# A change to a kernel

A Trainium2 kernel in raw Bass. Each change is traced through the code before it is run; then its result is given, and at the end why.

## The inputs

From the reference program:

~~~python
kernel_name = 'mk_seq_postln_d1_jaxref_r4_d93ed7'
~~~

The reference program's inputs, by name, type and shape:

~~~text
L0_attn_x: float32 [2, 2048, 256]
L0_attn_w_dw: float32 [256, 3]
L0_attn_w_pw: float32 [256, 256]
L0_attn_w_qkv: float32 [768, 256]
L0_attn_w_o: float32 [256, 256]
L0_attn_w_gate: float32 [256, 256]
L0_attn_b_gate: float32 [256]
L0_attn_ln_g: float32 [256]
L0_attn_ln_b: float32 [256]
L0_attn_w_moe_gate: float32 [4, 256]
L0_attn_w1: float32 [4, 1024, 256]
L0_attn_b1: float32 [4, 1024]
L0_attn_w2: float32 [4, 256, 1024]
L0_attn_b2: float32 [4, 256]
L0_ffn_W_router: float32 [256, 8]
L0_ffn_b_router: float32 [8]
L0_ffn_W1: float32 [8, 256, 1024]
L0_ffn_b1: float32 [8, 1024]
L0_ffn_W2: float32 [8, 1024, 256]
L0_ffn_b2: float32 [8, 256]
~~~

## The kernel

This version passes the check below. Parts that the changes do not touch are left out, as marked.

~~~python
from contextlib import ExitStack
import numpy as np
import concourse.bass as bass
from concourse import mybir
ALU = mybir.AluOpType
ACT = mybir.ActivationFunctionType
AX = mybir.AxisListType
F32 = mybir.dt.float32
F16 = mybir.dt.float16
U32 = mybir.dt.uint32
I32 = mybir.dt.int32
P = 128
B, T, D = 2, 2048, 256
NTOK = B * T
KD = D // P
CH = P
NCH = NTOK // CH
BLK = 512
CPB = BLK // CH
# ... lines 20 to 25 stand in the diff
E2 = 8
W1C, W2C = KD * FF, FC * D
WC = W1C + W2C
TILE = 256
CAP = NTOK + 2 * TILE
LEAST = 2 * NTOK // TILE
MOST = LEAST + E2
SCALE = 256.0
INV = 1.0 / SCALE
NR = 8
NG = NCH // NR
EPS = 1e-5
# ... lines 38 to 51 stand in the diff
R_PE = ["xt", "rl", "rk"]
R_POOL = ["veps", "rstd", "keepx", "sent"]
def build(nc, x, xT, small, wdw, rows, moe1, moe1_b, moe2, moe2_b, b2rows, rope, masks, out):
    nc.disable_value_cache = True
    with ExitStack() as ctx:
        def sb(name, shape, dt=F32):
            return ctx.enter_context(nc.sbuf_tensor(name, shape, dt))
# ... lines 59 to 65 left out
        small_hi, small_lo = sb("small_hi", [P, SMALL], F16), sb("small_lo", [P, SMALL], F16)
        w_hi, w_lo = sb("w_hi", [P, E1, WC], F16), sb("w_lo", [P, E1, WC], F16)
# ... lines 68 to 76 left out
        b2_row = sb("b2_row", [P, (E1 + E2) * D], F16)
        rope_s = sb("rope_s", [P, T // CH, 2, DH])
        masks_s = sb("masks_s", [P, masks.shape[1]])
        MO = {}
        o = 0
        for name, n in (("ident", P), ("causal", P), ("block", H // 2 * HE), ("even", 1), ("odd", 1),
                        ("keep", NCH + 1), ("new", NCH + 1), ("iota8", E2), ("base", E2)):
# ... lines 84 to 89 stand in the diff
        px5 = sb("px5", [P, D])
        zeros = px5
        xall = sb("xall", [P, NCH, D])
        xTb = sb("xTb", [P, 2, KD, BLK + 2])
        yT = sb("yT", [P, KD, CH])
        y_hi, y_lo = sb("y_hi", [P, KD, CH], F16), sb("y_lo", [P, KD, CH], F16)
        x2T = sb("x2T", [P, KD, CH + 1])
        x2_hi, x2_lo = sb("x2_hi", [P, KD, CH], F16), sb("x2_lo", [P, KD, CH], F16)
        dT, d_hi, d_lo = yT, y_hi, y_lo
        vext = sb("vext", [P, H, HE])
        x2tok = sb("x2tok", [P, D])
        gz, gt = sb("gz", [P, D]), sb("gt", [P, D])
# ... lines 102 to 110 stand in the diff
        a_hi, a_lo = sb("a_hi", [P, KD, CH], F16), sb("a_lo", [P, KD, CH], F16)
        g2, x3 = gz, sb("x3", [P, D])
        bn, mv, rstd = sb("bn", [P, 6]), sb("mv", [P, 2]), sb("rstd", [P, 1])
        h0 = sb("h0", [P, D])
        hT_hi, hT_lo = sb("hT_hi", [P, 2, KD, BLK], F16), sb("hT_lo", [P, 2, KD, BLK], F16)
        gm, gn, ge, gs, gr = sb("gm", [P, 1]), sb("gn", [P, 1]), sb("ge", [P, E1]), sb("gs", [P, 1]), sb("gr", [P, 1])
# ... lines 117 to 119 left out
        h_hi, h_lo = sb("h_hi", [P, 4, BLK], F16), sb("h_lo", [P, 4, BLK], F16)
        pbn, pmv, prstd = sb("pbn", [P, 6]), sb("pmv", [P, 2]), sb("prstd", [P, 1])
        px_hi, px_lo = sb("px_hi", [P, KD, CH], F16), sb("px_lo", [P, KD, CH], F16)
# ... lines 123 to 125 left out
        m1, m2, m12 = sb("m1", [P, E2]), sb("m2", [P, E2]), sb("m12", [P, E2], F16)
# ... lines 127 to 151 left out
        A = [ps(f"A{i}") for i in range(4)]
# ... lines 153 to 163 left out
        cst = sem("cst")
        b2_act, b2_dve = sem("b2_act"), sem("b2_dve")
        fdve, fact, fpe = sem("fdve"), sem("fact"), sem("fpe")
        tdve, tact, tpe, tpool = sem("tdve"), sem("tact"), sem("tpe"), sem("tpool")
# ... lines 168 to 180 left out
        def at(steps, q, name):
            if steps in (R_DVE, R_ACT, R_PE, R_POOL):
                q = q + 1
            return q * len(steps) + (steps.index(name) + 1)
        def before_chunk(eng, q, *waits, wait=None):
            for s, steps, name in waits:
                if not (isinstance(q, int) and q == 0):
                    wait(s, at(steps, q - 1, name)) if wait else eng.wait_ge(s, at(steps, q - 1, name))
# ... lines 189 to 194 left out
        def _(sp):
# ... lines 196 to 202 left out
            def load_xT(n):
                nb = n if n < NBLK else 0
# ... lines 205 to 260 left out
        def _(pe):
# ... lines 262 to 264 left out
            mm = nc.tensor.matmul
            def three(outp, wl, xl, first=True, last=True):
                n = len(wl[0])
                for k in range(n):
                    for i, (a, b) in enumerate(((0, 0), (0, 1), (1, 0))):
                        ins = mm(outp, wl[a][k], xl[b][k], start=first and k == 0 and i == 0,
                                 stop=last and k == n - 1 and i == 2, skip_group_check=True)
                return ins
            def ks(t, off=0, n=None):
                return [t[:, k, off:off + n] if n else t[:, k, :] for k in range(KD)]
            def front_pw(q):
                pe.wait_ge(fact, at(F_ACT, q, "yhi"))
                pe.wait_ge(fdve, at(F_DVE, q, "ylo"))
                before_chunk(pe, q, (tdve, T_DVE, "kvt"))
                for eh in range(KD):
                    ins = three(A[1][:, eh * P:(eh + 1) * P],
                                [ks(cols(small_hi, PW, D), eh * P, P), ks(cols(small_lo, PW, D), eh * P, P)],
                                [ks(y_hi), ks(y_lo)])
                ins.then_inc(fpe, 1)
            def front_qkv(q):
                pe.wait_ge(fact, at(F_ACT, q, "dhi"))
                pe.wait_ge(fdve, at(F_DVE, q, "dlo"))
                before_chunk(pe, q, (tact, T_ACT, "ahi"), (tdve, T_DVE, "alo"))
# ... lines 288 to 291 left out
                three(A[2][:, D:2 * D], [ks(d_hi), ks(d_lo)],
                      [ks(cols(small_hi, WG, D)), ks(cols(small_lo, WG, D))]).then_inc(fpe, 1)
                before_chunk(pe, q, (tdve, T_DVE, "attn"))
                if not (isinstance(q, int) and q <= 8):
                    pe.wait_ge(rdve, at(R_DVE, q - 9, "cnt"))
                for k in range(KD):
# ... lines 298 to 316 stand in the diff
                for half in range(KD):
                    o = half * H // 2 * HE
# ... lines 319 to 325 stand in the diff
                    ins = mm(A[1][:, half * H // 2 * HE:(half + 1) * H // 2 * HE], phi[:, D + half * P:D + (half + 1) * P],
                             vext[:, half * H // 2:(half + 1) * H // 2, :], start=True, stop=True, skip_group_check=True)
                ins.then_inc(tpe, 1)
            def at_(q):
                pe.wait_ge(tdve, at(T_DVE, q, "attn"))
                for k in range(KD):
                    ins = nc.tensor.transpose(A[2][:, k * P:(k + 1) * P], attn[:, k * P:(k + 1) * P], ident)
                ins.then_inc(tpe, 1)
            def wo(q):
                pe.wait_ge(tact, at(T_ACT, q, "ahi"))
                pe.wait_ge(tdve, at(T_DVE, q, "alo"))
                three(A[3][:, 0:D], [ks(a_hi), ks(a_lo)],
                      [ks(cols(small_hi, WO, D)), ks(cols(small_lo, WO, D))]).then_inc(tpe, 1)
            def ht(q):
                pe.wait_ge(tpool, at(T_POOL, q, "hb"))
                for k in range(KD):
                    ins = nc.tensor.transpose(A[3][:, D + k * P:D + (k + 1) * P], h0[:, k * P:(k + 1) * P], ident)
                ins.then_inc(tpe, 1)
            def lg(q, b, j):
                pe.wait_ge(tact, at(T_ACT, q, "hhi"))
                pe.wait_ge(tdve, at(T_DVE, q, "hlo"))
                s = b % 2
                three(A[3][:, 0:E1], [[t[:, s, k, j * P:(j + 1) * P] for k in range(KD)] for t in (hT_hi, hT_lo)],
                      [ks(cols(small_hi, MG, E1)), ks(cols(small_lo, MG, E1))]).then_inc(tpe, 1)
            def g1(b, n, i):
                e, c, s = n // FC, n % FC, b % 2
                u = i * E1 * FC + n
                if n == 0:
                    pe.wait_ge(tact, at(T_ACT, i * CPB + CPB - 1, "hhi"))
                    pe.wait_ge(tdve, at(T_DVE, i * CPB + CPB - 1, "hlo"))
# ... lines 356 to 361 left out
            def g2_(n, i):
# ... lines 363 to 366 left out
                if c == 0:
# ... lines 368 to 370 left out
                    for t in range(CPB):
                        mm(Yb[t // 2][:, (t % 2) * D:(t % 2 + 1) * D], ones[:, :], b2_row[:, e * D:(e + 1) * D],
                           start=t % 2 == 0, stop=False, skip_group_check=True)
                for t in range(CPB):
                    w = [t2[:, e, W1C + c * D:W1C + (c + 1) * D] for t2 in (w_hi, w_lo)]
                    ins = three(Yb[t // 2][:, (t % 2) * D:(t % 2 + 1) * D],
                                [[h_hi[:, s, t * P:(t + 1) * P]], [h_lo[:, s, t * P:(t + 1) * P]]],
                                [[w[0]], [w[1]]], first=False, last=c == FC - 1)
                ins.then_inc(g2_done, 1)
            def post_xt(p):
                pe.wait_ge(rdve, at(R_DVE, p, "x5"))
                before_chunk(pe, p, (rdve, R_DVE, "cnt"))
                for k in range(KD):
                    ins = nc.tensor.transpose(A[0][:, k * P:(k + 1) * P], px5[:, k * P:(k + 1) * P], ident)
                ins.then_inc(rpe, 1)
# ... lines 386 to 390 left out
            def post_rk(p):
                pe.wait_ge(rdve, at(R_DVE, p, "m12"))
                mm(A[0][:, 2 * D - 2 * E2:2 * D - E2], before[:, :], m12[:, :], start=True, stop=True, skip_group_check=True)
                mm(A[0][:, 2 * D - E2:2 * D], ones[:, :], m12[:, :], start=True, stop=True, skip_group_check=True)\
                    .then_inc(rpe, 1)
            def step(b, i, j, ffn=True, att=True, post=True):
# ... lines 397 to 403 stand in the diff
                        if c == 4: wo(q)
                    if post:
                        p = (i - 1) * CPB + j
                        if c == 4: post_xt(p)
                        if c == 5: post_rl(p)
                        if c == 6: post_rk(p)
                    if att:
                        if c == 6: ht(q); front_qkv(q + 1)
# ... lines 412 to 424 stand in the diff
            for j in range(CPB):
                step(-1, -1, j, ffn=False, post=False)
            for j in range(CPB):
                step(0, 0, j, post=False)
            with pe.Fori(0, (NBLK - 2) // 2) as i:
                for b in (1, 2):
                    for j in range(CPB):
                        step(b, 2 * i + b, j)
            pe.wait_ge(fact, at(F_ACT, NCH, "gt"))
            for j in range(CPB):
                step(NBLK - 1, NBLK - 1, j, att=False)
            for n in (2, 1):
                g2_(E1 * FC - n, NBLK - 1)
            for j in range(CPB):
                step(NBLK, NBLK, j, ffn=False, att=False)
            def transposes(g):
# ... lines 441 to 443 left out
                for s in range(2):
                    for k in range(KD):
                        ins = nc.tensor.transpose(A[0][:, k * TILE + s * P:k * TILE + (s + 1) * P],
                                                  xin[:, s, k * P:(k + 1) * P], ident)
                ins.then_inc(xt_done, 1)
            transposes(0)
            with pe.Fori(0, E2 // 2) as ep:
                for s in range(2):
# ... lines 452 to 456 left out
                    with pe.Fori(0, nt) as t:
# ... lines 458 to 460 left out
                        for n in range(FC + 4):
# ... lines 462 to 469 left out
                            if n >= 4:
# ... lines 471 to 479 left out
                                for r in range(2):
                                    ins = three(Yb[0][:, r * D:(r + 1) * D],
# ... lines 482 to 485 left out
        def _(dve):
# ... lines 487 to 490 left out
            def split_lo(out_, in_, hi, scale=1.0):
                return V.scalar_tensor_tensor(out=out_, in0=in_, scalar=scale, in1=hi, op0=ALU.mult, op1=ALU.subtract)
            def front_conv(q, b, j, i):
                xt = xTb[:, b % 2]
                if j == 0:
                    dve.wait_ge(l_xT, 16 * (i + 1))
                before_chunk(dve, q, (fact, F_ACT, "dhi"), (fdve, F_DVE, "dlo"))
                for tap in range(3):
                    for k in range(KD):
                        src, w = xt[:, k, j * CH + tap:j * CH + tap + CH], wdw_s[:, k * 3 + tap:k * 3 + tap + 1]
                        if tap == 0:
                            V.tensor_scalar(yT[:, k, :], src, w, None, ALU.mult).then_inc(fdve, 1)
                        else:
                            dve.wait_ge(fdve, at(F_DVE, q, f"conv{tap - 1}{'ab'[k]}"))
                            V.scalar_tensor_tensor(out=yT[:, k, :], in0=src, scalar=w, in1=yT[:, k, :],
                                                   op0=ALU.mult, op1=ALU.add).then_inc(fdve, 1)
                dve.wait_ge(fact, at(F_ACT, q, "yhi"))
                dve.wait_ge(fdve, at(F_DVE, q, "conv2b"))
                before_chunk(dve, q, (fpe, F_PE, "gate"))
                split_lo(y_lo[:, :, :], yT[:, :, :], y_hi[:, :, :]).then_inc(fdve, 1)
            def front_x2(q, b, j):
                xt = xTb[:, b % 2]
                before_chunk(dve, q, (fpe, F_PE, "x2t"), (fact, F_ACT, "x2hi"), (fdve, F_DVE, "delta"))
                if isinstance(q, int) and q == 0:
                    V.memset(x2T[:, :, 0:1], 0.0).then_inc(fdve, 1)
                else:
                    V.tensor_scalar(x2T[:, :, 0:1], x2T[:, :, CH:CH + 1], MO["keep"][:, bass.ds(q, 1)], None,
                                    ALU.mult).then_inc(fdve, 1)
                dve.wait_ge(fpe, at(F_PE, q, "pw"))
                dve.wait_ge(fdve, at(F_DVE, q, "halo"))
                V.scalar_tensor_tensor(out=x2T[:, :, 1:CH + 1], in0=A[1][:, 0:D].rearrange("p (k n) -> p k n", k=KD),
                                       scalar=INV, in1=xt[:, :, 2 + j * CH:2 + j * CH + CH],
                                       op0=ALU.mult, op1=ALU.add).then_inc(fdve, 1)
                dve.wait_ge(fdve, at(F_DVE, q, "x2"))
                V.scalar_tensor_tensor(out=x2T[:, :, 0:1], in0=x2T[:, :, 1:2], scalar=MO["new"][:, bass.ds(q, 1)],
                                       in1=x2T[:, :, 0:1], op0=ALU.mult, op1=ALU.add).then_inc(fdve, 1)
                dve.wait_ge(fdve, at(F_DVE, q, "first"))
                V.tensor_tensor(dT[:, :, :], x2T[:, :, 1:CH + 1], x2T[:, :, 0:CH], ALU.subtract).then_inc(fdve, 1)
                dve.wait_ge(fact, at(F_ACT, q, "x2hi"))
                before_chunk(dve, q, (fpe, F_PE, "v"))
                split_lo(x2_lo[:, :, :], x2T[:, :, 1:CH + 1], x2_hi[:, :, :]).then_inc(fdve, 1)
                dve.wait_ge(fact, at(F_ACT, q, "dhi"))
                dve.wait_ge(fdve, at(F_DVE, q, "delta"))
                split_lo(d_lo[:, :, :], dT[:, :, :], d_hi[:, :, :]).then_inc(fdve, 1)
            def front_phi(q, c):
                cos = rope_s[:, bass.ds(c, 1), 0, :].broadcast_to([P, 2 * H, DH])
                sin = rope_s[:, bass.ds(c, 1), 1, :].broadcast_to([P, 2 * H, DH])
                qk = A[1][:, :].rearrange("p (h d) -> p h d", d=DH)
                dve.wait_ge(fpe, at(F_PE, q, "qk"))
                before_chunk(dve, q, (fdve, F_DVE, "phi"), (tpe, T_PE, "at"))
                V.tensor_tensor(r1[:, :].rearrange("p (h d) -> p h d", d=DH), qk, cos, ALU.mult).then_inc(fdve, 1)
                r2v = r2[:, :].rearrange("p (h d) -> p h d", d=DH)
                V.tensor_tensor(r2v[:, :, 0:DH:2], qk[:, :, 1:DH:2], sin[:, :, 0:DH:2], ALU.mult).then_inc(fdve, 1)
                V.tensor_tensor(r2v[:, :, 1:DH:2], qk[:, :, 0:DH:2], sin[:, :, 1:DH:2], ALU.mult).then_inc(fdve, 1)
                dve.wait_ge(fdve, at(F_DVE, q, "rot_sin_b"))
                V.tensor_tensor(rq[:, :], r1[:, :], r2[:, :], ALU.add).then_inc(fdve, 1)
                dve.wait_ge(fdve, at(F_DVE, q, "rot"))
                V.tensor_scalar(phm[:, :], rq[:, :], 0.0, None, ALU.min).then_inc(fdve, 1)
            def front_phi2(q):
                dve.wait_ge(fact, at(F_ACT, q, "vext"))
                before_chunk(dve, q, (fact, F_ACT, "gt"), (tdve, T_DVE, "x3"))
                V.scalar_tensor_tensor(out=gz[:, :], in0=A[2][:, D:2 * D], scalar=INV, in1=rows_s[:, 0:D],
                                       op0=ALU.mult, op1=ALU.add).then_inc(fdve, 1)
                dve.wait_ge(fact, at(F_ACT, q, "phiexp"))
# ... lines 555 to 565 stand in the diff
            def tail_mask(q):
                dve.wait_ge(tpe, at(T_PE, q, "score"))
                before_chunk(dve, q, (tpe, T_PE, "av"))
                for j in range(4):
                    V.tensor_tensor(sm[:, j, :, :], A[j][:, :].rearrange("p (m n) -> p m n", m=4),
                                    causal.unsqueeze(1).broadcast_to([P, 4, CH]), ALU.mult).then_inc(tdve, 1)
            def tail_attn(q):
                o = A[0][:, 0:H * HE].rearrange("p (h e) -> p h e", e=HE)
                dve.wait_ge(tpe, at(T_PE, q, "av"))
                before_chunk(dve, q, (tdve, T_DVE, "attn"), (tpe, T_PE, "at"))
                V.tensor_scalar(den[:, :].unsqueeze(2), o[:, :, DH:HE], 1e-6, None, ALU.add).then_inc(tdve, 1)
                dve.wait_ge(tdve, at(T_DVE, q, "den"))
                V.reciprocal(rden[:, :], den[:, :]).then_inc(tdve, 1)
                dve.wait_ge(tdve, at(T_DVE, q, "rden"))
                V.tensor_tensor(attn[:, :].rearrange("p (h d) -> p h d", d=DH), o[:, :, 0:DH],
                                rden[:, :].unsqueeze(2).broadcast_to([P, H, DH]), ALU.mult).then_inc(tdve, 1)
                dve.wait_ge(tpe, at(T_PE, q, "kv"))
                V.tensor_tensor(kvt[:, :, :], A[1][:, 0:H * HE].rearrange("p (k n) -> p k n", k=KD),
                                MO["block"].unsqueeze(1).broadcast_to([P, KD, H // 2 * HE]), ALU.mult).then_inc(tdve, 1)
                dve.wait_ge(tdve, at(T_DVE, q, "kvt"))
                V.tensor_tensor(state[:, :, :], state[:, :, :], kvt[:, :, :], ALU.add).then_inc(tdve, 1)
            def tail_alo(q):
                dve.wait_ge(tact, at(T_ACT, q, "ahi"))
                before_chunk(dve, q, (tpe, T_PE, "wo"))
                split_lo(a_lo[:, :, :], A[2][:, 0:D].rearrange("p (k n) -> p k n", k=KD), a_hi[:, :, :]).then_inc(tdve, 1)
            def norm(sem_, steps, q, bn_, mv_, src, names):
                V.bn_stats(bn_[:, :], src).then_inc(sem_, 1)
# ... lines 593 to 595 left out
            def tail_x3(q):
                dve.wait_ge(tpe, at(T_PE, q, "wo"))
                dve.wait_ge(fact, at(F_ACT, q, "gt"))
                V.scalar_tensor_tensor(out=g2[:, :], in0=gt[:, :], scalar=1.0, in1=A[3][:, 0:D],
                                       op0=ALU.add, op1=ALU.mult).then_inc(tdve, 1)
                dve.wait_ge(tdve, at(T_DVE, q, "g2"))
                dve.wait_ge(fact, at(F_ACT, q, "x2tok"))
                before_chunk(dve, q, (tpool, T_POOL, "rstd"))
                V.scalar_tensor_tensor(out=x3[:, :], in0=g2[:, :], scalar=0.5 * INV, in1=x2tok[:, :],
                                       op0=ALU.mult, op1=ALU.add).then_inc(tdve, 1)
                dve.wait_ge(tdve, at(T_DVE, q, "x3"))
                norm(tdve, T_DVE, q, bn, mv, x3[:, :], ("bn",))
            def tail_h0(q):
                dve.wait_ge(tpool, at(T_POOL, q, "rstd"))
                dve.wait_ge(tdve, at(T_DVE, q, "aggr"))
                before_chunk(dve, q, (tpe, T_PE, "ht"))
                V.tensor_scalar(h0[:, :], x3[:, :], mv[:, 0:1], rstd[:, 0:1], ALU.subtract, ALU.mult).then_inc(tdve, 1)
            def tail_hlo(q, b, j):
                dve.wait_ge(tact, at(T_ACT, q, "hhi"))
                split_lo(hT_lo[:, b % 2, :, j * CH:(j + 1) * CH], A[3][:, D:2 * D].rearrange("p (k n) -> p k n", k=KD),
                         hT_hi[:, b % 2, :, j * CH:(j + 1) * CH]).then_inc(tdve, 1)
            def tail_gmax(q):
                dve.wait_ge(tpe, at(T_PE, q, "lg"))
                before_chunk(dve, q, (tdve, T_DVE, "gw"), (tact, T_ACT, "gexp"))
                V.tensor_reduce(gm[:, :], A[3][:, 0:E1], AX.X, ALU.max).then_inc(tdve, 1)
                dve.wait_ge(tdve, at(T_DVE, q, "gmax"))
                V.tensor_scalar(gn[:, :], gm[:, :], -INV, None, ALU.mult).then_inc(tdve, 1)
            def tail_gate(q, b, j):
                dve.wait_ge(tact, at(T_ACT, q, "gexp"))
# ... lines 625 to 637 left out
            def comb(e, b, i):
                dve.wait_ge(g2_done, (i * E1 + e + 1) * FC)
                for t in range(CPB):
# ... lines 641 to 646 left out
                    V.scalar_tensor_tensor(out=a, in0=Yb[t // 2][:, (t % 2) * D:(t % 2 + 1) * D],
                                           scalar=gw[:, b % 2, t, e:e + 1], in1=a,
                                           op0=ALU.mult, op1=ALU.add).then_inc(comb_done, 1)
# ... lines 650 to 653 left out
            def post_x5(p, b, j):
                dve.wait_ge(rpool, at(R_POOL, p, "rstd"))
                dve.wait_ge(rdve, at(R_DVE, p, "aggr"))
                before_chunk(dve, p, (rpe, R_PE, "xt"), (rpool, R_POOL, "sent"))
                V.tensor_scalar(px5[:, :], acc[:, b % 2, j, :],
                                pmv[:, 0:1], prstd[:, 0:1], ALU.subtract, ALU.mult).then_inc(rdve, 1)
            def post_xlo(p):
                dve.wait_ge(ract, at(R_ACT, p, "xhi"))
                before_chunk(dve, p, (rpe, R_PE, "rl"))
                split_lo(px_lo[:, :, :], A[0][:, 0:D].rearrange("p (k n) -> p k n", k=KD), px_hi[:, :, :]).then_inc(rdve, 1)
            def post_route(p):
                dve.wait_ge(rpe, at(R_PE, p, "rl"))
                before_chunk(dve, p, (rdve, R_DVE, "pos"))
                V.scalar_tensor_tensor(out=plg[:, :], in0=A[0][:, D:D + E2], scalar=INV, in1=rows_s[:, 3 * D:3 * D + E2],
                                       op0=ALU.mult, op1=ALU.add).then_inc(rdve, 1)
# ... lines 669 to 676 left out
                V.tensor_scalar(m1[:, :], MO["iota8"], topi[:, 0:1], None, ALU.is_equal).then_inc(rdve, 1)
                V.tensor_scalar(m2[:, :], MO["iota8"], topi[:, 1:2], None, ALU.is_equal).then_inc(rdve, 1)
                dve.wait_ge(rdve, at(R_DVE, p, "m2"))
                before_chunk(dve, p, (rpe, R_PE, "rk"))
                V.tensor_tensor(m12[:, :], m1[:, :], m2[:, :], ALU.add).then_inc(rdve, 1)
            def post_rank(p):
                dve.wait_ge(rpe, at(R_PE, p, "rk"))
                before_chunk(dve, p, (rdve, R_DVE, "cnt"))
                V.tensor_tensor(rank[:, :], A[0][:, 2 * D - 2 * E2:2 * D - E2], count[:, :], ALU.add).then_inc(rdve, 1)
                dve.wait_ge(rdve, at(R_DVE, p, "rank"))
                for n, m in enumerate((m1, m2)):
                    V.tensor_tensor_reduce(junk[:, n, :], m[:, :], rank[:, :], 1.0, 0.0, ALU.mult, ALU.add,
# ... lines 689 to 693 left out
            def step(b, i, j, ffn=True, att=True, post=True, w_split=False):
                q = (i + 1) * CPB + j
                nb, nj = b + 1 + (j == CPB - 1), (j + 1) % CPB
                p = (i - 1) * CPB + j
                for c in range(FC):
                    if ffn and c == 2:
                        if j > 0:
                            comb(j - 1, b, i)
# ... lines 702 to 708 stand in the diff
                        if c == 4: tail_x3(q)
                        if c == 5: tail_h0(q)
                    if post:
                        if c == 2: post_norm(p, b - 1, j, i - 1)
                        if c == 3: post_x5(p, b - 1, j)
                        if c == 4: post_xlo(p)
                        if c == 5: post_route(p)
                        if c == 6: post_rank(p)
                    if att:
                        if c == 6: tail_hlo(q, b + 1, j); front_phi(q + 1, row_chunk(q + 1))
                        if c == 7: tail_gmax(q); front_phi2(q + 1); tail_gate(q, b + 1, j)
                    if w_split:
                        if c == 1: split_half_lo(2 * j)
# ... lines 722 to 727 stand in the diff
            V.memset(mhalf[:, :], -0.5).then_inc(cst, 1)
# ... lines 729 to 738 stand in the diff
                split_lo(small_lo[:, n * W1C:n * W1C + w], stage[:, n, 0:w], small_hi[:, n * W1C:n * W1C + w], SCALE)\
                    .then_inc(small_split, 1)
            nb = (E1 + E2) * D
            dve.wait_ge(b2_act, 1)
            split_lo(b2_l, b2_f[:, 0:nb], b2_h, SCALE).then_inc(b2_dve, 1)
            dve.wait_ge(b2_dve, 1)
            V.tensor_scalar(b2_h, b2_h, b2_f[:, nb:nb + 1], None, ALU.mult).then_inc(b2_dve, 1)
            dve.wait_ge(b2_dve, 2)
            V.scalar_tensor_tensor(out=b2_row[0:2, :], in0=b2_l, scalar=b2_f[:, nb + 1:nb + 2], in1=b2_h,
                                   op0=ALU.mult, op1=ALU.add).then_inc(b2_dve, 1)
            front_conv(0, 0, 0, 0)
# ... lines 750 to 755 stand in the diff
                step(0, 0, j, post=False)
            dve.wait_ge(z_done, 16 * E2)
            with dve.Fori(0, (NBLK - 2) // 2) as i:
                for b in (1, 2):
                    for j in range(CPB):
                        step(b, 2 * i + b, j)
            for j in range(CPB):
                step(NBLK - 1, NBLK - 1, j, att=False)
            comb(E1 - 1, NBLK - 1, NBLK - 1)
            for j in range(CPB):
                step(NBLK, NBLK, j, ffn=False, att=False)
            chain = [0]
            def link(ins):
                chain[0] += 1
                ins.then_inc(cnt_chain, 1)
                dve.wait_ge(cnt_chain, chain[0])
            dve.wait_ge(rdve, at(R_DVE, NCH - 1, "pos"))
            link(V.tensor_tensor(cf[:, :], count[:, :], MO["base"], ALU.subtract))
# ... lines 774 to 783 left out
            link(V.tensor_scalar(shift[:, :], tabf[:, E2:2 * E2], float(TILE), None, ALU.mult))
# ... lines 785 to 817 left out
            def sums(i):
                for r in range(NR):
# ... lines 820 to 822 left out
                    for a in range(2):
                        V.scalar_tensor_tensor(out=xr, in0=rows8[:, r, a, :], scalar=wt[:, a, bass.ds(n, 1)], in1=xr,
                                               op0=ALU.mult, op1=ALU.add).then_inc(sum_done, 1)
# ... lines 826 to 830 left out
            def norms(i, g):
                for r in range(NR):
                    n = i * NR + r
                    V.tensor_scalar(fin[:, g, r, :], xall[:, bass.ds(n, 1), :].rearrange("p a d -> p (a d)"),
                                    fmv[:, r, 0:1], frs[:, r:r + 1], ALU.subtract, ALU.mult).then_inc(normed, 1)
# ... lines 836 to 842 left out
        def _(act):
# ... lines 844 to 846 left out
            def copy(out_, in_, scale=1.0):
                return S.activation(out_, in_, ACT.Copy, scale=scale)
            def front_yhi(q):
                act.wait_ge(fdve, at(F_DVE, q, "conv2b"))
                before_chunk(act, q, (fpe, F_PE, "gate"), (fdve, F_DVE, "dlo"))
                copy(y_hi[:, :, :], yT[:, :, :]).then_inc(fact, 1)
            def front_x2(q):
                act.wait_ge(fdve, at(F_DVE, q, "x2"))
                before_chunk(act, q, (fpe, F_PE, "gate"))
                copy(x2_hi[:, :, :], x2T[:, :, 1:CH + 1]).then_inc(fact, 1)
                act.wait_ge(fdve, at(F_DVE, q, "delta"))
                copy(d_hi[:, :, :], dT[:, :, :]).then_inc(fact, 1)
            def front_evac(q):
                act.wait_ge(fpe, at(F_PE, q, "x2t"))
                before_chunk(act, q, (tpe, T_PE, "kv"), (tdve, T_DVE, "x3"))
                copy(vext[:, :, 0:DH], A[2][:, 0:D].rearrange("p (h d) -> p h d", d=DH), INV).then_inc(fact, 1)
                copy(x2tok[:, :], A[0][:, D:2 * D]).then_inc(fact, 1)
            def front_exp(q):
                act.wait_ge(fdve, at(F_DVE, q, "phimin"))
                before_chunk(act, q, (fdve, F_DVE, "phi"))
                S.activation(phe[:, :], phm[:, :], ACT.Exp).then_inc(fact, 1)
            def front_gt(q):
# ... lines 869 to 879 stand in the diff
                copy(a_hi[:, :, :], A[2][:, 0:D].rearrange("p (k n) -> p k n", k=KD)).then_inc(tact, 1)
            def tail_hhi(q, b, j):
                act.wait_ge(tpe, at(T_PE, q, "ht"))
                copy(hT_hi[:, b % 2, :, j * CH:(j + 1) * CH],
                     A[3][:, D:2 * D].rearrange("p (k n) -> p k n", k=KD)).then_inc(tact, 1)
            def tail_gexp(q):
                act.wait_ge(tdve, at(T_DVE, q, "ngmax"))
                act.wait_ge(tpe, at(T_PE, q, "lg"))
                S.activation(ge[:, :], A[3][:, 0:E1], ACT.Exp, bias=gn[:, 0:1], scale=INV, accum_out=gs[:, 0:1])\
                    .then_inc(tact, 1)
            def silu(n, i):
# ... lines 891 to 900 left out
                copy(h_hi[:, n % 4, :], s32[:, n % 2, :]).then_inc(hhi_done, 1)
            def post_xhi(p):
                act.wait_ge(rpe, at(R_PE, p, "xt"))
                before_chunk(act, p, (rpe, R_PE, "rl"))
                copy(px_hi[:, :, :], A[0][:, 0:D].rearrange("p (k n) -> p k n", k=KD)).then_inc(ract, 1)
            def step(b, i, j, ffn=True, att=True, post=True, w_split=False):
# ... lines 907 to 913 stand in the diff
                    if post and c == 4:
# ... lines 915 to 921 stand in the diff
            def split_half_hi(n):
                act.wait_ge(l_stage[n % 2], 16 * (n // 2 + 2))
                if n == 4:
                    act.wait_ge(b2_dve, 3)
                copy(w_hi[:, n // 2, (n % 2) * W1C:(n % 2 + 1) * W1C], stage[:, n % 2, :], SCALE).then_inc(whi_done, 1)
            for n in range(2):
# ... lines 928 to 931 left out
                copy(small_hi[:, n * W1C:n * W1C + w], stage[:, n, 0:w], SCALE).then_inc(small_split, 1)
            act.wait_ge(l_const, 16 * 7)
            copy(b2_h, b2_f[:, 0:(E1 + E2) * D], SCALE).then_inc(b2_act, 1)
            front_yhi(0)
            front_x2(0)
            act.wait_ge(cst, 1)
            copy(vext[:, :, DH:HE], ones[:, 0:H].unsqueeze(2)).then_inc(b2_act, 1)
# ... lines 939 to 944 stand in the diff
                step(0, 0, j, post=False)
            with act.Fori(0, (NBLK - 2) // 2) as i:
                for b in (1, 2):
                    for j in range(CPB):
                        step(b, 2 * i + b, j)
            for j in range(CPB):
                step(NBLK - 1, NBLK - 1, j, att=False)
            for j in range(CPB):
                step(NBLK, NBLK, j, ffn=False, att=False)
            act.wait_ge(rdve, at(R_DVE, NCH - 1, "dlt"))
            S.activation(wexp[:, :], dlt[:, :], ACT.Exp).then_inc(wexp_done, 1)
            def tile_hi(g):
# ... lines 957 to 959 left out
                copy(xt_hi[:, :, :], A[0][:, :].rearrange("p (k n) -> p k n", k=KD)).then_inc(xthi_done, 1)
            act.wait_ge(tab_ready, 1)
            tile_hi(0)
            with act.Fori(0, E2) as e:
                nt = act.value_load(tab[0:1, bass.ds(e, 1)], min_val=1, max_val=NTOK // TILE)
                tb = act.value_load(tab[0:1, bass.ds(e + E2, 1)], min_val=0, max_val=MOST)
                with act.Fori(0, nt) as t:
                    g = act.snap(tb + t)
                    for c in range(FC):
# ... lines 969 to 978 left out
                        copy(u_hi[:, c, :], u32t[:, c % 4, :]).then_inc(uhi_done, 1)
# ... lines 980 to 984 left out
        def _(pool):
            pool.sem_inc(rpool, len(R_POOL))
            G = nc.gpsimd
            def wait(s, value):
                pool.wait_ge(s, value)
                pool.sem_inc(passed, 1)
            def split(src, hi, lo, waits):
                k = 3 * (waits - 2 * E1)
                G.tensor_scalar(src, src, SCALE, 1.0, ALU.mult, ALU.mult).then_inc(wch, 1)
                wait(wch, k + 1)
                G.tensor_copy(hi, src).then_inc(wch, 1)
                wait(wch, k + 2)
                G.tensor_tensor(lo, src, hi, ALU.subtract).then_inc(wch, 1)
                wait(wch, k + 3)
# ... lines 999 to 1004 stand in the diff
                G.tensor_tensor(acc[:, b % 2, j, :], xall[:, bass.ds(q, 1), :].rearrange("p a d -> p (a d)"), x3[:, :],
                                ALU.add).then_inc(tpool, 1)
                wait(tdve, at(T_DVE, q, "aggr"))
                before_chunk(pool, q, (tdve, T_DVE, "h0"), wait=wait)
                G.tensor_scalar(rstd[:, :], mv[:, 1:2], EPS, 1.0, ALU.add, ALU.mult).then_inc(tpool, 1)
                wait(tpool, at(T_POOL, q, "veps"))
                G.tensor_tensor(rstd[:, :], rstd[:, :], mhalf[:, :], ALU.pow).then_inc(tpool, 1)
                wait(tdve, at(T_DVE, q, "h0"))
                G.tensor_tensor(h0[:, :], h0[:, :], rows_s[:, D:2 * D], ALU.mult).then_inc(tpool, 1)
                wait(tpool, at(T_POOL, q, "hg"))
                G.tensor_tensor(h0[:, :], h0[:, :], rows_s[:, 2 * D:3 * D], ALU.add).then_inc(tpool, 1)
            def post_rstd(p):
                wait(rdve, at(R_DVE, p, "aggr"))
                before_chunk(pool, p, (rdve, R_DVE, "x5"), wait=wait)
                G.tensor_scalar(prstd[:, :], pmv[:, 1:2], EPS, 1.0, ALU.add, ALU.mult).then_inc(rpool, 1)
                wait(rpool, at(R_POOL, p, "veps"))
                G.tensor_tensor(prstd[:, :], prstd[:, :], mhalf[:, :], ALU.pow).then_inc(rpool, 1)
            def post_keep(p):
                wait(rdve, at(R_DVE, p, "x5"))
                G.tensor_copy(xall[:, bass.ds(p, 1), :].rearrange("p a d -> p (a d)"), px5[:, :]).then_inc(rpool, 1)
            def post_scatter(p):
                wait(rdve, at(R_DVE, p, "idx"))
                for n in range(2):
                    G.indirect_dma_start(xg[:, :], bass.IndirectOffsetOnAxis(idx[:, n:n + 1], 0), px5[:, :], None)\
                        .then_inc(scat, 16)
                wait(scat, 32 * (p + 1))
                pool.sem_inc(rpool, 1)
            def step(b, i, j, ffn=True, att=True, post=True):
# ... lines 1033 to 1035 left out
                if att:
                    if j == 0:
                        wait(l_x, 16 * (i + 2))
# ... lines 1039 to 1041 left out
            def split_half(n):
                wait(l_stage[n % 2], 16 * (n // 2 + 2))
                hi, lo = (w[:, 0, (n % 2) * W1C:(n % 2 + 1) * W1C] for w in (e_hi, e_lo))
                split(stage[:, n % 2, :], hi, lo, n)
            for n in range(2):
                wait(small_split, 2 * (n + 1))
                pool.sem_inc(stage_used, 1)
            wait(cst, 2)
            for j in range(CPB):
                step(-1, -1, j, ffn=False, post=False)
                for n in range(2):
                    wait(w_ready, 2 * j + n + 1)
# ... lines 1054 to 1056 left out
            wait(z_done, 16 * E2)
# ... lines 1058 to 1099 left out
def _layout(a):
    f = {k: np.ascontiguousarray(np.asarray(v)) for k, v in a.items()}
    part = lambda m: m.reshape(KD, P, -1).transpose(1, 0, 2).reshape(P, -1)
    at, ff = "L0_attn_", "L0_ffn_"
# ... lines 1104 to 1127 left out
    keep = (chunks % (T // CH) != 0).astype(np.float32)
# ... lines 1129 to 1147 left out
~~~

## The check

Each version is built for the chip and then run in the instruction-level simulator with its race detector on. The run must end, and the outputs must be finite and agree with the reference within bounds. A version can fail by a data race, a semaphore race, a deadlock, NaN or inf, wrong values, a read of memory that it has not written, or a refusal by the build. The simulator fills memory that was never written with NaN and refuses most reads of bytes that still belong to an earlier tile.

## Change 1, to the kernel above

~~~diff
--- before.py
+++ after.py
@@ -20,6 +20,7 @@
 NBLK = NTOK // BLK
 BPB = T // BLK
 H, DH = 16, 16
+NP = 4 * H * DH
 HE = DH + 1
 E1, FF = 4, 1024
 FC = FF // P
@@ -38,14 +39,15 @@
 PW, QKV, WO, WG, MG, RT = 0, 512, 2048, 2560, 3072, 3080
 SMALL = 3096
 F_DVE = ["conv0a", "conv0b", "conv1a", "conv1b", "conv2a", "conv2b", "ylo", "halo", "x2", "first",
-         "delta", "x2lo", "dlo", "rot_cos", "rot_sin_a", "rot_sin_b", "rot", "phimin", "gz", "phi"]
-F_ACT = ["yhi", "x2hi", "dhi", "vext", "x2tok", "phiexp", "gt"]
+         "delta", "x2lo", "dlo", "rot_cos", "rot_sin_a", "rot_sin_b", "rot", "phimin", "gz", "phi",
+         "qlo", "klo"]
+F_ACT = ["yhi", "x2hi", "dhi", "vext", "x2tok", "phiexp", "gt", "qhi", "khi"]
 F_PE = ["pw", "qk", "v", "gate", "x2t"]
-T_DVE = ["qx0", "qx1", "keep", "mask0", "mask1", "mask2", "mask3", "den", "rden", "attn", "kvt",
+T_DVE = ["kS", "keep", "mask0", "mask1", "mask2", "mask3", "den", "rden", "attn", "kvt",
          "kvadd", "alo", "g2", "x3", "bn", "aggr", "h0", "hlo", "gmax", "ngmax", "rsum", "gw"]
-T_ACT = ["qT", "kT", "ahi", "hhi", "gexp"]
+T_ACT = ["qS", "qT", "ahi", "hhi", "gexp"]
 T_PE = ["phit", "score", "av", "kv", "at", "wo", "ht", "lg"]
-T_POOL = ["xres", "veps", "rstd", "hg", "hb"]
+T_POOL = ["clear", "xres", "veps", "rstd", "hg", "hb"]
 R_DVE = ["bn", "aggr", "x5", "xlo", "lg", "top", "dlt", "topi", "m1", "m2", "m12", "rank", "p1", "p2",
          "cnt", "idx", "pos"]
 R_ACT = ["xhi"]
@@ -84,6 +86,7 @@
             MO[name] = masks_s[:, o:o + n]
             o += n
         ident, causal = MO["ident"], MO["causal"]
+        ident16 = sb("ident16", [P, P], F16)
         before = sb("before", [P, P], F16)
         ones = sb("ones", [P, P], F16)
         mhalf = sb("mhalf", [P, 1])
@@ -102,9 +105,11 @@
         r1, r2, rq = sb("r1", [P, 2 * D]), sb("r2", [P, 2 * D]), sb("rq", [P, 2 * D])
         phm, phe = r1, r2
         phi = sb("phi", [P, 2 * D])
-        kTs, qTs = (r2[:, n * D:(n + 1) * D].rearrange("p (k n) -> p k n", k=KD) for n in range(2))
-        qx = r1[:, :].rearrange("p (k a n) -> p k a n", k=KD, a=2)
+        qTs = r2[:, D:2 * D].rearrange("p (k n) -> p k n", k=KD)
         sm = sb("sm", [P, 4, 4, CH])
+        parts = sm[:, :, :, :].rearrange("p a b n -> p (a b n)").bitcast(F16)
+        qp, kp = (parts[:, n * NP:(n + 1) * NP].rearrange("p (h c d) -> p h c d", c=4, d=DH) for n in range(2))
+        qS, kS = (parts[:, n * NP:(n + 1) * NP].rearrange("p (g n) -> p g n", n=CH) for n in (2, 3))
         state, kvt = sb("state", [P, KD, H // 2 * HE]), sb("kvt", [P, KD, H // 2 * HE])
         den, rden = sb("den", [P, H]), sb("rden", [P, H])
         attn = rq[:, 0:D]
@@ -298,19 +303,24 @@
                     ins = nc.tensor.transpose(A[0][:, D + k * P:D + (k + 1) * P], x2T[:, k, 1:CH + 1], ident)
                 ins.then_inc(fpe, 1)
             def phit(q):
-                pe.wait_ge(fdve, at(F_DVE, q, "phi"))
-                before_chunk(pe, q, (tdve, T_DVE, "gmax"), (tact, T_ACT, "gexp"))
-                for n in range(4):
+                pe.wait_ge(fdve, at(F_DVE, q, "klo"))
+                pe.wait_ge(fact, at(F_ACT, q, "khi"))
+                before_chunk(pe, q, (tdve, T_DVE, "gmax"), (tact, T_ACT, "gexp"), (tpool, T_POOL, "clear"))
+                for src, bank in ((parts[:, 0:NP], A[1]), (parts[:, NP:2 * NP], A[2])):
+                    for g in range(H // 2):
+                        nc.tensor.transpose(bank[:, :].bitcast(F16)[:, g * P:(g + 1) * P], src[:, g * P:(g + 1) * P],
+                                            ident16[:, :])
+                for n in range(KD):
                     ins = nc.tensor.transpose(A[3][:, n * P:(n + 1) * P], phi[:, n * P:(n + 1) * P], ident)
                 ins.then_inc(tpe, 1)
             def score(q):
-                pe.wait_ge(tact, at(T_ACT, q, "kT"))
-                pe.wait_ge(tdve, at(T_DVE, q, "qx1"))
+                pe.wait_ge(tact, at(T_ACT, q, "qT"))
+                pe.wait_ge(tdve, at(T_DVE, q, "kS"))
                 pe.wait_ge(fact, at(F_ACT, q, "x2tok"))
-                for half in range(KD):
-                    for j in range(4):
-                        ins = mm(A[j][:, half * D:(half + 1) * D], kTs[32 * j:32 * j + 32, half, :],
-                                 qx[32 * j:32 * j + 32, half, :, :], start=True, stop=True, skip_group_check=True)
+                for h in range(H):
+                    bank, o, r = (h % 2) * 2 + h // 8, (h % 8) // 2 * CH, (h % 2) * 64
+                    ins = mm(A[bank][:, o:o + CH], kS[r:r + 3 * DH, h // 2, :], qS[r:r + 3 * DH, h // 2, :],
+                             start=True, stop=True, skip_group_check=True)
                 ins.then_inc(tpe, 1)
             def av(q):
                 pe.wait_ge(tdve, at(T_DVE, q, "mask3"))
@@ -319,7 +329,7 @@
                     mm(A[0][:, o:o + H // 2 * HE], qTs[:, half, :], state[:, half, :],
                        start=half == 0, stop=False, skip_group_check=True)
                     for h8 in range(H // 2):
-                        ins = mm(A[0][:, o + h8 * HE:o + (h8 + 1) * HE], sm[:, h8 // 2, half * 2 + h8 % 2, :],
+                        ins = mm(A[0][:, o + h8 * HE:o + (h8 + 1) * HE], sm[:, (h8 % 2) * 2 + half, h8 // 2, :],
                                  vext[:, half * H // 2 + h8, :], start=False, stop=True, skip_group_check=True)
                 ins.then_inc(tpe, 1)
                 for half in range(KD):
@@ -397,7 +407,6 @@
                 q = (i + 1) * CPB + j
                 for c in range(FC):
                     if att:
-                        if c == 0: phit(q)
                         if c == 1: score(q)
                         if c == 2: av(q)
                         if c == 3: at_(q); front_pw(q + 1)
@@ -412,13 +421,15 @@
                         if c == 7: lg(q, b + 1, j)
                     if ffn:
                         g1(b, j * FC + c, i)
+                    if att and c == 0: phit(q)
+                    if ffn:
                         n = j * FC + c - 2
                         if n >= 0:
                             g2_(n, i)
                         elif not (isinstance(i, int) and i == 0):
                             g2_(n + E1 * FC, i - 1)
             pe.wait_ge(small_split, 4)
-            pe.wait_ge(cst, 7)
+            pe.wait_ge(cst, 9)
             pe.wait_ge(l_const, 16 * 7)
             front_pw(0)
             front_qkv(0)
@@ -555,11 +566,15 @@
                 before_chunk(dve, q, (tpe, T_PE, "kv"))
                 V.scalar_tensor_tensor(out=phi[:, :], in0=rq[:, :], scalar=0.0, in1=phe[:, :],
                                        op0=ALU.max, op1=ALU.add).then_inc(fdve, 1)
-            def tail_qx(q):
-                dve.wait_ge(tact, at(T_ACT, q, "qT"))
-                before_chunk(dve, q, (tpe, T_PE, "score"))
-                for par, name in enumerate(("even", "odd")):
-                    V.tensor_scalar(qx[:, :, par, :], qTs, MO[name], None, ALU.mult).then_inc(tdve, 1)
+            def front_lo(q):
+                dve.wait_ge(fact, at(F_ACT, q, "khi"))
+                dve.wait_ge(fdve, at(F_DVE, q, "phi"))
+                for n, (t, lo) in enumerate(((qp, 2), (kp, 1))):
+                    split_lo(t[:, :, lo, :], phi[:, n * D:(n + 1) * D].rearrange("p (h d) -> p h d", d=DH), t[:, :, 0, :])\
+                        .then_inc(fdve, 1)
+            def tail_kS(q):
+                dve.wait_ge(tpe, at(T_PE, q, "phit"))
+                V.tensor_copy(kS, A[2][:, :].bitcast(F16).rearrange("p (g n) -> p g n", n=CH)).then_inc(tdve, 1)
                 before_chunk(dve, q, (tdve, T_DVE, "kvadd"), (tpe, T_PE, "av"))
                 V.tensor_scalar(state[:, :, :], state[:, :, :], MO["keep"][:, bass.ds(q, 1)], None,
                                 ALU.mult).then_inc(tdve, 1)
@@ -702,7 +717,7 @@
                         elif not (isinstance(i, int) and i == 0):
                             comb(E1 - 1, b - 1, i - 1)
                     if att:
-                        if c == 0: tail_qx(q); front_conv(q + 1, nb, nj, i + 1 + (j == CPB - 1))
+                        if c == 0: tail_kS(q); front_conv(q + 1, nb, nj, i + 1 + (j == CPB - 1))
                         if c == 1: tail_mask(q)
                         if c == 2: tail_attn(q)
                         if c == 3: tail_alo(q); front_x2(q + 1, nb, nj)
@@ -722,6 +737,7 @@
                         if c == 4: split_half_lo(2 * j + 1)
                     if ffn:
                         hlo(j * FC + c, i)
+                    if att and c == 7: front_lo(q + 1)
             def row_chunk(q):
                 return q % (T // CH)
             V.memset(ones[:, :], 1.0).then_inc(cst, 1)
@@ -729,10 +745,12 @@
             V.memset(state[:, :, :], 0.0).then_inc(cst, 1)
             V.memset(zeros[:, :], 0.0).then_inc(cst, 1)
             V.memset(b2_row[:, :], 0.0).then_inc(cst, 1)
+            V.memset(parts, 0.0).then_inc(cst, 1)
             dve.wait_ge(l_const, 16 * 7)
             V.tensor_tensor(before[:, :], causal, ident, ALU.subtract).then_inc(cst, 1)
             V.tensor_copy(count[:, :], MO["base"]).then_inc(cst, 1)
-            dve.wait_ge(cst, 7)
+            V.tensor_copy(ident16[:, :], ident).then_inc(cst, 1)
+            dve.wait_ge(cst, 9)
             for n in range(2):
                 w = W1C if n == 0 else SMALL - W1C
                 dve.wait_ge(small_split, n * 2 + 1)
@@ -750,6 +768,7 @@
             front_x2(0, 0, 0)
             front_phi(0, 0)
             front_phi2(0)
+            front_lo(0)
             for j in range(CPB):
                 step(-1, -1, j, ffn=False, post=False, w_split=True)
             for j in range(CPB):
@@ -869,11 +888,16 @@
                 act.wait_ge(fdve, at(F_DVE, q, "gz"))
                 before_chunk(act, q, (tdve, T_DVE, "g2"))
                 S.activation(gt[:, :], gz[:, :], ACT.Tanh, scale=0.5).then_inc(fact, 1)
+            def front_hi(q):
+                act.wait_ge(fdve, at(F_DVE, q, "phi"))
+                before_chunk(act, q, (tpe, T_PE, "av"))
+                for n, to in enumerate((qp[:, :, 0:2, :], kp[:, :, 0:3:2, :])):
+                    copy(to, phi[:, n * D:(n + 1) * D].rearrange("p (h d) -> p h d", d=DH).unsqueeze(2)
+                         .broadcast_to([P, H, 2, DH])).then_inc(fact, 1)
             def tail_T(q):
                 act.wait_ge(tpe, at(T_PE, q, "phit"))
-                before_chunk(act, q, (tpe, T_PE, "av"))
+                copy(qS, A[1][:, :].bitcast(F16).rearrange("p (g n) -> p g n", n=CH)).then_inc(tact, 1)
                 copy(qTs[:, :, :], A[3][:, 0:D].rearrange("p (k n) -> p k n", k=KD)).then_inc(tact, 1)
-                copy(kTs[:, :, :], A[3][:, D:2 * D].rearrange("p (k n) -> p k n", k=KD)).then_inc(tact, 1)
             def tail_ahi(q):
                 act.wait_ge(tpe, at(T_PE, q, "at"))
                 before_chunk(act, q, (tpe, T_PE, "wo"), (tdve, T_DVE, "alo"))
@@ -907,7 +931,6 @@
                 q = (i + 1) * CPB + j
                 for c in range(FC):
                     if att:
-                        if c == 0: tail_T(q)
                         if c == 3: tail_ahi(q); front_x2(q + 1)
                         if c == 6: tail_hhi(q, b + 1, j); front_evac(q + 1)
                         if c == 7: front_exp(q + 1); tail_gexp(q); front_gt(q + 1)
@@ -915,7 +938,8 @@
                         post_xhi((i - 1) * CPB + j)
                     if ffn:
                         silu(j * FC + c, i)
-                    if att and c == 0: front_yhi(q + 1)
+                    if att and c == 0: tail_T(q); front_yhi(q + 1)
+                    if att and c == 7: front_hi(q + 1)
                     if w_split:
                         if c == 1: split_half_hi(2 * j)
                         if c == 4: split_half_hi(2 * j + 1)
@@ -939,6 +963,7 @@
             front_evac(0)
             front_exp(0)
             front_gt(0)
+            front_hi(0)
             for j in range(CPB):
                 step(-1, -1, j, ffn=False, post=False, w_split=True)
             for j in range(CPB):
@@ -999,6 +1024,9 @@
                 pool.sem_inc(stage_used, 1)
                 pool.sem_inc(w_ready, 1)
             def tail(q, b, j):
+                wait(tpe, at(T_PE, q, "av"))
+                G.memset(parts[:, 0:2 * NP].rearrange("p (h c d) -> p h c d", c=4, d=DH)[:, :, 3, :], 0.0)\
+                    .then_inc(tpool, 1)
                 wait(tdve, at(T_DVE, q, "x3"))
                 if not (isinstance(q, int) and q < 2 * CPB):
                     wait(rdve, at(R_DVE, q - 2 * CPB, "x5"))
~~~

### Trace

1. Hunks in order.
- `NP = 4*16*16 = 1024`.
- Step lists: F_DVE gains `qlo`, `klo` (22 names). F_ACT gains `qhi`, `khi` (9). T_DVE swaps `qx0`, `qx1` for `kS` (23). T_ACT becomes `qS`, `qT`, … (5). T_POOL gains `clear` (6).
- `ident16` is a new 256-byte row per partition.
- `kTs` and `qx` go; `parts`, `qp`, `kp`, `qS`, `kS` are views of `sm`.
- PE: `phit` writes A[1], A[2], A[3]; `score` and the `sm` index in `av` change; `phit` moves behind `g1`; `cst` goes to 9.
- DVE: `front_lo`, `tail_kS`, `memset` of `parts`, `ident16` copy.
- ACT: `front_hi`; `tail_T` moves behind `silu`.
- Pool: `clear` memset.

2. Layout. `sm` has 4*4*128 = 2048 fp32, so 4096 fp16. `qp` is 0..1023 (bytes of sm[0]), `kp` 1024..2047 (sm[1]), `qS` 2048..3071 (sm[2]), `kS` 3072..4095 (sm[3]). Each head takes 64 elements, slots c = 0..3 of 16. The views fill `sm` exactly, with nothing out of bounds.

3. Do the split terms form the right product? q slots 0,1 hold hi and slot 2 lo; k slots 0,2 hold hi and slot 1 lo. Pairs give qhi·khi + qhi·klo + qlo·khi. Only lo·lo is lost, around 2^-22 relative. `split_lo(t[:, :, lo, :], phi…, t[:, :, 0, :])` subtracts slot 0, which is hi in both. The values are right.

4. Indices after the transpose. Group g holds columns 128g..128g+127, heads 2g and 2g+1, so head h is on partitions (h%2)*64 onward of group h//2. `kS[r:r+48, h//2]` matches. Head 0: bank 0, column 0. Head 7: bank 2, o = 7//2*128 = 384. Head 15: bank 3, 384. In `av`, half=1, h8=7 reads `sm[:, 3, 3, :]`, head 15; half=0, h8=7 reads `sm[:, 2, 3, :]`, head 7. Every bank gets four heads of 128 columns, all 512 that `tail_mask` reads. The operand order (k stationary, q moving) stays, so the causal mask keeps its orientation.

5. Row tiles and banks. Even heads use rows from 0 into banks 0 and 1; odd heads use rows from 64 into banks 2 and 3. The Trainium skill's PSUM page says different row tiles must not write one bank together; here they never share one. Start partitions 0 and 64 with 48 rows are legal tile starts. Each score is one start matmul on its own columns, so clearing bits elsewhere in the bank harms no open sum.

6. New PSUM output: fp16 transposes, 8*128*2 = 2048 bytes, one bank. Input, identity and output are all fp16. Runs are even and aligned, the case where the PSUM page says each element lands at its own address. ACT and DVE may read fp16 there. Later uses of A[1] and A[2] begin with start matmuls.

7. Does `phit(q)` overwrite unread A[1] or A[2]? A[1] held qk(q), read by the rotation ops before `phi`; `at(F_DVE, q, "klo")` lies behind them. A[2] held v, read by `vext`, and gate, read by `gz`: `khi` is behind `vext` on ACT, `klo` behind `gz` on DVE. A[3] held logits, covered by `gmax` and `gexp` of q-1. All three banks are free.

8. Does `score(q)` overwrite banks still being evacuated? `qT` is after `qS` on ACT, covering reads of A[1] and A[3]; `kS` covers A[2]; `x2tok` covers A[0]. The two evacuators use different banks, so no ACT/DVE collision arises.

9. `tail_T` lost its wait on av(q-1). It still waits for `at(T_PE, q, "phit")`, which comes after av, kv, at of q-1 on PE. The old readers of `qTs` and of sm[2] have completed. `tail_kS` writes sm[3] behind the same wait. This removal closes.

10. Reuse of `sm` across chunks. `front_hi(q+1)` waits for phi(q+1) and av(q). `front_lo(q+1)` waits for khi(q+1), which inherits av(q). `tail_mask(q)` writes all of `sm` after score(q), hence after phit(q) read qp and kp and score read qS and kS. Nothing reads the parts after that.

11. Slot 3 after masking holds fp32 bytes that could be fp16 NaN patterns, and the transpose reads all 64 columns. Who restores zeros? Initially `V.memset(parts, 0.0)`. Later Pool waits for av(q) and clears `[:, :, 3, :]` over 32 head blocks (2*NP/64 = 32). `phit(q+1)` has `(tpool, T_POOL, "clear")`, the value of chunk q. For q=1 that is 0*6+1 = 1; for q=31, 30*6+1 = 181. `front_hi` and `front_lo` touch elements 0..47 of each 64 and the memset touches 48..63: byte-disjoint.

12. Counts against issue order. DVE at c=7: gmax, ngmax, gz, phi, rsum, gw, `hlo`, then qlo, klo; at c=0: kS, keep, conv. ACT at c=7: phiexp, gexp, gt, silu, qhi, khi; at c=0: silu, qS, qT, yhi. Pool: clear, xres, … Each agrees with its list. Setup gives `fact` 9 and `fdve` 22 for chunk 0, as phit(0) expects.

13. `cst`: ones, mhalf, state, zeros, b2_row, parts, before, count, ident16 make 9; waits of 9 match. Printed earlier waits (1 and 2) keep their meaning since parts comes sixth. SP waits are left out, but the first five ordinals are unchanged.

14. Cycle through the moved `phit`? PE at c=0 issues g1, then phit, needing klo, khi and clear(q-1). DVE reached klo after hlo of c=7, ACT khi after silu of c=7, both fed by the previous g1. Of what PE issues at c=0, ACT's silu there needs only this g1, issued before phit. DVE waits for phit, then runs conv and hlo; g2 at c=0 needs the c=6 products. For n=0, g1 waits on hhi and hlo of q-1, already issued ahead. Pool reaches clear(q-1) no later than hb(q-1), which `ht(q-1)` already needed. No cycle.

15. Other buffers. `phi` is rewritten for q+1 only after kv(q), behind the parts' reads. `r2`'s upper half, `qTs`, is rewritten at rot_sin after at(q). `front_hi(NCH)` and `front_lo(NCH)` write `sm` once more unread; any late alias is on left-out lines. The b2 temporaries seem tied to the weights, since `n == 4` waits for `b2_dve`. SBUF growth is 256 bytes; the total cannot be formed.

16. Operand forms: ACT copies with [P,16,2,16] stepped or broadcast views, Pool memset on SBUF fp16, DVE with one PSUM input. All are legal for their engines.

17. No fault stands. The riskiest new access is Pool's clear inside `sm`, closed by its wait on av(q) and by phit's wait on `clear`. The forecast is a pass, with residual doubt in left-out aliases.

Verdict before the run: it passes the check (chance of passing: 80 in 100).

### Result

The version passed the check.

## Why change 1 passed

A near version failed with a data race:

~~~text
PsumBankConflict: PSUM bank conflict (core 0): PE WRITE(A0) and the earlier PE WRITE(A0) both use PSUM bank 0, partitions 0-31, and nothing orders them: the earlier instruction is PE instruction #51 and engine PE is only synchronized with PE instructions through #50. PSUM collision: two Tensor Engine matmuls from different row tiles (stationary operands at SBUF partitions 0 and 64, tiling mode 64x128) write the same PSUM bank quadrant (partitions 0-127 and 0-127) without ordering. The PE array runs different row tiles of one tiling mode concurrently; on trn2 this is NRT error 1004 (PSUM_COLLISION) at 4 or more fp32 columns per matmul and silently wrong sums at 1-2 columns.
[cut]
~~~

From that version to this one (the hunks that bear on the fault; 3 others are left out):

~~~diff
--- before.py
+++ after.py
@@ -319,7 +319,6 @@
                 pe.wait_ge(fact, at(F_ACT, q, "x2tok"))
                 for h in range(H):
-                    half, h8, r = h // 8, h % 8, (h % 2) * 64
-                    o = (half * 2 + h8 % 2) * CH
-                    ins = mm(A[h8 // 2][:, o:o + CH], kS[r:r + 3 * DH, h // 2, :], qS[r:r + 3 * DH, h // 2, :],
+                    bank, o, r = (h % 2) * 2 + h // 8, (h % 8) // 2 * CH, (h % 2) * 64
+                    ins = mm(A[bank][:, o:o + CH], kS[r:r + 3 * DH, h // 2, :], qS[r:r + 3 * DH, h // 2, :],
                              start=True, stop=True, skip_group_check=True)
                 ins.then_inc(tpe, 1)
@@ -331,5 +330,5 @@
                        start=half == 0, stop=False, skip_group_check=True)
                     for h8 in range(H // 2):
-                        ins = mm(A[0][:, o + h8 * HE:o + (h8 + 1) * HE], sm[:, h8 // 2, half * 2 + h8 % 2, :],
+                        ins = mm(A[0][:, o + h8 * HE:o + (h8 + 1) * HE], sm[:, (h8 % 2) * 2 + half, h8 // 2, :],
                                  vext[:, half * H // 2 + h8, :], start=False, stop=True, skip_group_check=True)
                 ins.then_inc(tpe, 1)
~~~

The riskiest place is `score`. Each head multiplies 48 rows that start at partition 0 (even head) or 64 (odd head), so two row tiles of the PE array are in use. The rule, given by the message and by the Trainium skill's PSUM page, is that matmuls from different row tiles of one tiling mode must not write one bank quadrant unordered.

The line that keeps it right is `bank, o, r = (h % 2) * 2 + h // 8, (h % 8) // 2 * CH, (h % 2) * 64`. Even heads write A[0] and A[1], and odd heads write A[2] and A[3], so each bank has one row tile.

The near version wrote `A[h8 // 2]` with the same `r`. Heads 0 and 1 both went to A[0] from partitions 0 and 64. The message names two PE writes of A0, stationary operands at 0 and 64, mode 64x128. They are likely heads 0 and 1, since the message gives no head number.

`av` follows the new layout with `sm[:, (h8 % 2) * 2 + half, h8 // 2, :]`.

Whether the near version had `clear` and phit's wait on it is not shown, since 3 hunks are left out. Its run stopped at the bank conflict, so it does not test what a stale slot 3 would do. Here `wait(tpe, at(T_PE, q, "av"))` and `(tpool, T_POOL, "clear")` order that memset.

On a chip. No chip run of this version is shown, and a pass in the simulator leaves that open.

The trace in hindsight. The forecast was right. Step 5 decided it, since it states the row-tile rule and finds one tile per bank; step 4 confirms the matching `av` indices. Step 1 is false in "T_DVE swaps `qx0`, `qx1` for `kS` (23)": two names leave and one enters, so the list has 22. Step 17 named the `clear` memset as the riskiest access, while the near run failed at the bank choice that step 5 closed. Steps 13 and 15 rested partly on left-out lines (SP waits, late aliases, the b2 temporaries, the space total); the pass settles these for the simulator and the build.

To carry over. When small-K matmuls are moved to operands at different start partitions, list for each matmul its row tile, its tiling mode and its PSUM bank, and check that no bank quadrant gets unordered writes from two row tiles of one tiling mode; then check that the readers use the same new layout.
